# A change to a kernel

A Trainium2 kernel in raw Bass. Each change is traced through the code before it is run; then its result is given, and at the end why.

## The inputs

From the reference program:

~~~python
kernel_name = 'mk_recurrent_d2_jaxref_r8_2f9d27'
~~~

The reference program's inputs, by name, type and shape:

~~~text
L0_attn_x: float32 [2, 1024, 128]
L0_attn_W_dq: float32 [64, 128]
L0_attn_W_uq: float32 [128, 64]
L0_attn_W_dkv: float32 [64, 128]
L0_attn_W_uk: float32 [128, 64]
L0_attn_W_uv: float32 [128, 64]
L0_attn_W_o: float32 [128, 128]
L0_ffn_w_gate: float32 [352, 128]
L0_ffn_w_up: float32 [352, 128]
L0_ffn_w_down: float32 [128, 352]
L1_attn_Wq: float32 [6, 128, 128]
L1_attn_bq: float32 [6, 128]
L1_attn_Wk: float32 [6, 128, 128]
L1_attn_bk: float32 [6, 128]
L1_attn_Wv: float32 [6, 128, 128]
L1_attn_bv: float32 [6, 128]
L1_attn_Wo: float32 [6, 128, 128]
L1_attn_bo: float32 [6, 128]
L1_attn_g1: float32 [6, 128]
L1_attn_be1: float32 [6, 128]
L1_attn_W1: float32 [6, 128, 512]
L1_attn_b1: float32 [6, 512]
L1_attn_W2: float32 [6, 512, 128]
L1_attn_b2: float32 [6, 128]
L1_attn_g2: float32 [6, 128]
L1_attn_be2: float32 [6, 128]
L1_attn_gf: float32 [128]
L1_attn_bf: float32 [128]
L1_ffn_gate_w: float32 [128, 32]
L1_ffn_shared_gate_w: float32 [128, 256]
L1_ffn_shared_up_w: float32 [128, 256]
L1_ffn_shared_down_w: float32 [256, 128]
L1_ffn_routed_gate_w: float32 [32, 128, 256]
L1_ffn_routed_up_w: float32 [32, 128, 256]
L1_ffn_routed_down_w: float32 [32, 256, 128]
~~~

## The kernel

This version passes the check below. Parts that the changes do not touch are left out, as marked.

~~~python
from contextlib import ExitStack
import concourse.bass as bass
from concourse import mybir
F32 = mybir.dt.float32
BF16 = mybir.dt.bfloat16
U32 = mybir.dt.uint32
I32 = mybir.dt.int32
ALU = mybir.AluOpType
ACT = mybir.ActivationFunctionType
X = mybir.AxisListType.X
P = 128
B, T, C = 2, 1024, 128
# ... lines 13 to 36 left out
def pool_constants(pool, g):
    zeroed = 0
    for t, value in ((g.ident, 0.0), (g.minus_half, -0.5), (g.ones16, 1.0), (g.mask_tok, 0.0), (g.mask_key, 0.0), (g.zeros, 0.0),
# ... lines 40 to 43 left out
    pool.affine_select(out=g.ident, in_=g.ident, compare_op=ALU.not_equal, fill=1.0, base=0,
# ... lines 45 to 63 left out
def dve_masks(dve, g):
    dve.wait_ge(g.s_const, 8)
    dve.tensor_copy(g.ident16, g.ident).then_inc(g.s_mask, 1)
    dve.tensor_copy(g.mask_tok16, g.mask_tok).then_inc(g.s_mask, 1)
    dve.tensor_copy(g.mask_key16, g.mask_key).then_inc(g.s_mask, 1)
    dve.tensor_copy(g.block_mask.rearrange("p (h m) -> p h m", m=D),
                    g.head_mask.unsqueeze(2).to_broadcast([P, H, D])).then_inc(g.s_mask, 1)
    dve.tensor_reduce(g.var_mask, g.head_mask.rearrange("p (r v) -> p v r", v=VAR), X, ALU.max).then_inc(g.s_mask, 1)
    dve.wait_ge(g.s_mask, 5)
    dve.tensor_copy(g.quad_mask.rearrange("p (v m) -> p v m", m=D),
                    g.var_mask.unsqueeze(2).to_broadcast([P, VAR, D])).then_inc(g.s_mask, 1)
# ... lines 75 to 100 left out
def attention_and_ffn(nc, g, new_sem, x, a, f):
# ... lines 102 to 112 left out
    PIECES = sorted([(at, "w", n) for n, at in enumerate(W_AT)] + [(at, "x", n) for n, at in enumerate(X_AT)])
# ... lines 114 to 165 left out
    out_normed = new_sem("out_normed")
# ... lines 167 to 219 left out
    with ExitStack() as ctx:
# ... lines 221 to 234 left out
        p2 = [ps(f"p2_{i}", [P, 512]) for i in range(2)]
        po = ps("po", [P, 512])
        ptr = ps("ptr", [P, 4, 4, 32])
# ... lines 238 to 258 left out
        pw = [p1[0][:, 0, :], p1[0][:, 1, :], ptr[:, :, :, :].rearrange("p a b c -> p (a b c)")]
        pp = [p1[1][:, 0, :], p1[1][:, 1, :], p1[0][:, 0, :], p1[0][:, 1, :]]
        pt = [p2[0], p2[1]]
        pv = [po[:, :].rearrange("p (n c) -> p n c", c=C), ptr[:, :, :, :].rearrange("p a b c -> p a (b c)")]
# ... lines 263 to 274 left out
        def pe_weights(pe):
            pe.wait_ge(g.s_const, 1)
            pe.wait_ge(w_loaded, 16 * 6)
            for s, (out, lhs, rhs) in enumerate(steps):
# ... lines 279 to 283 left out
                if rhs is None:
                    pe.transpose(o, lhs[:, :], g.ident).then_inc(w_pe, 1)
                else:
                    pe.matmul(o, lhs[:, :], rhs[:, :], start=True, stop=True).then_inc(w_pe, 1)
        def pe_turn_x(pe, b):
# ... lines 289 to 291 left out
            for k in range(4):
                last = pe.transpose(pt[b % 2][:, P * k:P * k + P], g.xn[:, 4 * b + k, :], g.ident)
# ... lines 294 to 406 left out
        def score_bank(i, n):
            if last(i) and n % 4 >= 2:
                return p1[1][:, n % 4 - 2, :]
            return p2[n % 2]
        def pe_turn_xq(pe, n):
            buf = bank_free(pe, ("xt", 0, n))
            pe.wait_ge(q_done, 1 + PIECES.index((X_AT[n], "x", n)))
            for k in range(2):
                last = pe.transpose(buf[:, 0, P * k:P * k + P], g.xn[:, 2 * n + k, :], g.ident)
            last.then_inc(xt_turned, 1)
        def pe_turn_w(pe, n):
            buf = bank_free(pe, ("wt", 0, n))
            pe.wait_ge(q_done, 1 + PIECES.index((W_AT[(2, 3, 5)[n]], "w", (2, 3, 5)[n])))
            if n < 2:
                for k in range(5 * n, (5, 8)[n]):
                    at = WROWS * (k - 5 * n)
                    last = pe.transpose(buf[:, 0, at:at + WROWS], w_gu[:, C * k:C * k + C], g.ident[0:WROWS, 0:WROWS])
            else:
                for c, (lo, w) in enumerate(CHUNKS):
                    last = pe.transpose(buf[0:w, 0, P * c:P * c + P], w_dn[:, lo:lo + w], g.ident)
# ... lines 427 to 434 left out
        def pe_turn_h(pe, t):
            buf = bank_free(pe, ("turn", 0, t))
            pe.wait_ge(h_quant, t + 1)
            for c, (lo, w) in enumerate(CHUNKS):
                last = pe.transpose(buf[0:w, 0, P * c:P * c + P], hid_q[:, t % 2, lo:lo + w], g.ident)
# ... lines 440 to 447 left out
        def pe_params(pe):
            buf = bank_free(pe, ("params", 0, 0))
            pe.wait_ge(g.params_cols_in, 16 * 7)
            pe.transpose(buf[:, 0, 0:10 * LAYERS], g.by_row, g.ident[0:10 * LAYERS, 0:10 * LAYERS]).then_inc(params_turned, 1)
        def pe_units(pe, G, sub):
            for kind, i, n in units_at(G, sub):
                if kind == "max":
                    pe_unit(pe, i, n)
                if kind == "top0":
                    pe_max_half(pe, n)
                if kind == "top":
                    pe_max(pe, i)
                if kind == "wt":
                    pe_turn_w(pe, n)
                if kind == "xt":
                    pe_turn_xq(pe, n)
                if kind == "up":
                    pe_up(pe, n)
                if kind == "turn":
                    pe_turn_h(pe, n)
                if kind == "down":
                    pe_down(pe, n)
                if kind == "params":
                    pe_params(pe)
        def pe_unread(pe, bank, n):
            for _ in range(n):
                pe.matmul(bank, g.ident16, g.ident16.unsqueeze(1).to_broadcast([P, 4, P]), start=True, stop=True)
        def pe_unit(pe, i, u):
            qt, heads = UNITS[u]
            pe_unread(pe, ptr[:, :, :, :].rearrange("p k r m -> p k (r m)"), UNREAD.get((i, u), 0))
            buf = bank_free(pe, ("max", i, u))
            if u == 0:
                after(pe, packed, i, PACKED, 0)
            keys = (qt + 1) * P
            for n, h in enumerate(heads):
                for lo in range(0, keys, 512):
                    w = min(512, keys - lo)
                    bank = n + lo // 512
                    diag = lo + w == keys
                    last = pe.matmul(buf[:, bank, 0:w], q_at(i, h, qt * P, P, KROWS), k_at(i, h, lo, w, KROWS),
                                     start=True, stop=not diag)
                    if diag:
                        last = pe.matmul(buf[:, bank, w - P:w], g.ident16, g.mask_tok16, start=False, stop=True)
            last.then_inc(sc1_ready, 1)
        def pe_max_half(pe, f):
            pe_unread(pe, ptr[:, :, :, :].rearrange("p k r m -> p k (r m)"), 5)
            buf = bank_free(pe, ("top0", 0, f))
            pe.wait_ge(sc1_reduced, (LOW, NU)[f])
            pe.transpose(buf[0:16, 0, 0:P], rowmax[:, f, :, :].rearrange("p r t -> p (r t)"), g.ident).then_inc(max0_turned, 1)
        def pe_max(pe, i):
            buf = bank_free(pe, ("top", i, 0))
            after(pe, sc1_reduced, i, NU, NU)
            pe.transpose(buf[0:32, 0, 0:P], rowmax[:, :, :, :].rearrange("p f r t -> p (f r t)"), g.ident).then_inc(max_turned, 1)
        def pe_scores(pe, i, s, r):
            q, kt = STEPS[s]
            j = max(0, kt - 4 * q)
            n = 4 * s + r
            if not last(i) or n < 2:
                after(pe, exp_done, i, 4 * NS, n - 1)
            elif n < 4:
                released(pe, LAST_USER[1])
            else:
                after(pe, exp_done, i, 4 * NS, n - 3)
            bank = score_bank(i, n)
            done = pe.matmul(bank[:, P * j:512], k_at(i, r, kt * P, P), q_at(i, r, 512 * q + P * j, 512 - P * j),
                             start=True, stop=kt < 4 * q)
            if kt >= 4 * q:
                done = pe.matmul(bank[:, P * j:P * j + P], g.ident16, g.mask_key16, start=False, stop=True)
            done.then_inc(sc2_ready, 1)
        def pe_values(pe, i, s):
            q, kt = STEPS[s]
            j = max(0, kt - 4 * q)
            if s == 0:
                after(pe, v_staged, i, 1, 5)
            if kt == 0:
                after(pe, out_kept, i, 2, q)
            for r in range(4):
                after(pe, exp_done, i, 4 * NS, 4 * s + r + 1)
                last = pe.matmul(po[32 * r:32 * r + 32, P * j:512], v_now[i % 2][:, r, kt, :], probs[:, 4 * (s % 2) + r, P * j:512],
                                 start=kt == 0, stop=kt == 4 * q + 3)
            last.then_inc(pv_done, 1)
        def pe_turn(pe, i, q):
            after(pe, out_kept, i, 2, q + 1)
            after(pe, out_normed, i, 2, q)
            for k in range(4):
# ... lines 533 to 538 stand in the diff
                pe_units(pe, NS * i + s, -1)
                if first(i) and s in (0, 4):
                    pe.wait_ge(max0_row, (16, 32)[s // 4])
                pe_scores(pe, i, s, 0)
                pe_scores(pe, i, s, 1)
                pe_units(pe, NS * i + s, 0)
                if s > 0:
                    pe_values(pe, i, s - 1)
                if s == 4 and not first(i):
                    pe_turn(pe, i - 1, 1)
                if s == 8:
                    pe_turn(pe, i, 0)
                pe_scores(pe, i, s, 2)
                pe_units(pe, NS * i + s, 1)
                pe_scores(pe, i, s, 3)
                pe_units(pe, NS * i + s, 2)
            pe_values(pe, i, NS - 1)
        def act_units(act, G):
            for kind, _, n in units_at(G, 0):
                if kind == "xt":
                    act.wait_ge(xt_turned, n + 1)
                    act.activation(x_qt[:, XQ * n:XQ * n + XQ], bank_of(("xt", 0, n))[:, 0, 0:XQ], ACT.Copy).then_inc(x_staged, 1)
                if kind == "wt":
                    buf = bank_of(("wt", 0, n))
                    act.wait_ge(wt_turned, n + 1)
                    if n < 2:
                        lo, hi = (0, 5 * WROWS, 8 * WROWS)[n:n + 2]
                        act.activation(wt_gu[:, lo:hi], buf[:, 0, 0:hi - lo], ACT.Copy).then_inc(wt_kept, 1)
                    else:
                        act.activation(wt_dn[:, 0:2, :].rearrange("p c n -> p (c n)"), buf[:, 0, 0:2 * P], ACT.Copy)
                        act.activation(wt_dn[0:96, 2, :], buf[0:96, 0, 2 * P:3 * P], ACT.Copy).then_inc(wt_kept, 1)
                if kind == "up":
                    act.wait_ge(gu_ready, n + 1)
                    if n >= 2:
                        act.wait_ge(h_made, n - 1)
                    act.activation(silu[:, n % 2, :], bank_of(("up", 0, n))[:, 0, 0:FF], ACT.Silu).then_inc(silu_done, 1)
                if kind == "turn":
                    buf = bank_of(("turn", 0, n))
                    act.wait_ge(h_turned, n + 1)
                    if n >= 2:
                        act.wait_ge(y_ready, n - 1)
                    act.activation(hid_t[:, n % 2, 0:2, :].rearrange("p c n -> p (c n)"), buf[:, 0, 0:2 * P], ACT.Copy).then_inc(h_kept, 1)
                    act.activation(hid_t[0:96, n % 2, 2, :], buf[0:96, 0, 2 * P:3 * P], ACT.Copy).then_inc(h_kept, 1)
                if kind == "down":
                    act.wait_ge(y_ready, n + 1)
                    act.activation(g.gate[:, C * n:C * n + C], bank_of(("down", 0, n))[:, 0, 0:C], ACT.Copy).then_inc(y_kept, 1)
                if kind == "params":
                    pt_cols = bank_of(("params", 0, 0))[:, 0, 0:10 * LAYERS]
                    act.wait_ge(params_turned, 1)
                    act.activation(g.cols, pt_cols, ACT.Copy)
                    act.activation(g.cols_neg, pt_cols[:, 0:2 * LAYERS], ACT.Copy, scale=-1.0)
                    act.activation(g.cols_up, pt_cols[:, 0:2 * LAYERS], ACT.Identity, bias=g.ones[:, 0:1]).then_inc(params_kept, 1)
            if G in UP_AT[1:]:
                act_silu(act, UP_AT.index(G) - 1)
        def act_silu(act, b):
            here = g.gate[:, 4 * C * b:4 * C * b + 4 * C]
            act.wait_ge(y_kept, 4 * b + 4)
            act.activation(here, here, ACT.Silu).then_inc(y_silu, 1)
        def act_item(act, i):
            for s, (q, kt) in enumerate(STEPS):
                j = max(0, kt - 4 * q)
                for r in range(4):
                    n = 4 * s + r
                    after(act, sc2_ready, i, 4 * NS, n + 1)
                    if r == 0:
                        after(act, pv_done, i, NS, s - 1)
                    act.activation(probs[:, 4 * (s % 2) + r, P * j:512], score_bank(i, n)[:, P * j:512], ACT.Exp).then_inc(exp_done, 1)
                    if r == 1:
                        act_units(act, NS * i + s)
                if s == 0 and not first(i):
                    act_keep(act, i - 1, 1)
                if s == 4:
                    act_keep(act, i, 0)
        def act_keep(act, i, q):
            after(act, pv_done, i, NS, 4 if q == 0 else NS)
            after(act, out_turned, i, 2, q)
            act.activation(out_t[:, :], po[:, :], ACT.Copy).then_inc(out_kept, 1)
        def dve_unit(dve, i, u):
            qt, heads = UNITS[u]
            h, n, keys = heads[0], len(heads), (qt + 1) * P
# ... lines 619 to 659 left out
        def dve_norm(dve, i, q):
            after(dve, out_turned, i, 2, q + 1)
            if q == 1:
                after(dve, out_normed, i, 2, 1)
            else:
                after(dve, out_normed, i, 2, 0)
            dve.reciprocal(rden[:, :, :], ptr[:, :, :, D]).then_inc(out_link, 1)
            after(dve, out_link, i, 2, q + 1)
            for k in range(4):
                last = dve.tensor_tensor(g.attn[:, (i * TB + 4 * q + k) * 32:(i * TB + 4 * q + k + 1) * 32].rearrange("p (r m) -> p r m", m=D),
                                         ptr[:, k, :, 0:D], rden[:, k, :].unsqueeze(2).to_broadcast([P, 4, D]), ALU.mult)
            last.then_inc(out_normed, 1)
# ... lines 672 to 685 left out
        def dve_piece_scale(dve, p):
            _, kind, n = PIECES[p]
# ... lines 688 to 698 left out
        def pool_piece_norm(pool, p):
            _, kind, n = PIECES[p]
# ... lines 701 to 703 left out
            pool.tensor_tensor(three(xq_work[0:rows, 0:width]), three(here),
                               xq_inv[0:rows, 0:width // FB].unsqueeze(2).to_broadcast([rows, width // FB, FB]), ALU.mult).then_inc(q_normed, 1)
        def dve_piece_round(dve, p):
            _, kind, n = PIECES[p]
# ... lines 708 to 715 left out
        def pool_piece_dequant(pool, p):
            _, kind, n = PIECES[p]
# ... lines 718 to 720 left out
            pool.tensor_tensor(three(here), three(xq_work[0:rows, 0:width]),
                               xq_scale[0:rows, 0:width // FB].unsqueeze(2).to_broadcast([rows, width // FB, FB]), ALU.mult).then_inc(q_done, 1)
        def spread(t, n):
            return t[:, n % 2, :].unsqueeze(2).to_broadcast([P, FF // FB, FB])
# ... lines 725 to 755 left out
        def dve_sum(dve, b):
# ... lines 757 to 761 left out
            after(dve, out_normed, 4 * seq + 3, 2, half + 1)
# ... lines 763 to 777 left out
        def dve_quantise(dve, G, half):
            for p, (at, _, _) in enumerate(PIECES):
# ... lines 780 to 811 left out
        def pool_item(pool, i):
            for s in range(NS):
# ... lines 814 to 816 left out
                for p, (at, _, _) in enumerate(PIECES):
# ... lines 818 to 826 left out
                if G - 1 in SUM_AT:
                    pool_rstd1(pool, SUM_AT.index(G - 1))
        def max_to_pack(sp, i, f, done):
            dst = g.qpack[KROWS:SROWS, i % PACK_RING * 4 * T:(i % PACK_RING + 1) * 4 * T]
            sp.dma_start(dst.rearrange("p (r f n) -> p r f n", r=4, f=2)[:, :, f, :],
                         g.max_dram[2 * i + f].rearrange("p (r t) q -> p r (t q)", r=4)).then_inc(done, 16)
        def sp_max_half(sp, f):
            sp.wait_ge(max0_split, f + 1)
            sp.dma_start(g.max_dram[f].rearrange("p n q -> n p q"), max_part[0:16, :, :]).then_inc(max0_stored, 16)
            sp.wait_ge(max0_stored, 16 * f + 16)
            max_to_pack(sp, 0, f, max0_row)
        def sp_max(sp, i):
            after(sp, max_split, i - 1, 1, 1)
            for f in range(2):
                sp.dma_start(g.max_dram[2 * i + f].rearrange("p n q -> n p q"), max_part[16 * f:16 * f + 16, :, :]).then_inc(max_stored, 16)
            after(sp, max_stored, i - 1, 32, 32)
            for f in range(2):
                max_to_pack(sp, i, f, max_row)
        def pool_stage(pool, i):
            after(pool, pv_done, i, NS, -NS)
            pool.tensor_copy(v_now[i % 2][:, :, :, 0:D].rearrange("p r t m -> p (r t) m"),
                             g.v_aug[:, i * 4 * TB * D:(i + 1) * 4 * TB * D].rearrange("p (a m) -> p a m", m=D)).then_inc(v_staged, 1)
        with nc.Block() as block:
            @block.sync
            def _(sp):
                for b in range(4):
                    sp.dma_start(g.x[:, 4 * b:4 * b + 4, :], x[:, 4 * b:4 * b + 4, :]).then_inc(x_in[b], 16)
                sp.dma_start(w_gu[:, 0:4 * C].rearrange("p (g k) -> p g k", k=C), f.w_gate.rearrange("(g p) k -> p g k", p=WROWS)).then_inc(fw_in, 16)
                sp.dma_start(w_gu[:, 4 * C:8 * C].rearrange("p (g k) -> p g k", k=C), f.w_up.rearrange("(g p) k -> p g k", p=WROWS)).then_inc(fw_in, 16)
                sp.dma_start(w_dn[:, :], f.w_down).then_inc(fw_in, 16)
                sp.wait_ge(g.s_zero, 3)
                sp.dma_start(g.kpack[KROWS:SROWS, :].rearrange("p (r n) -> p r n", n=512),
                             g.ones16.unsqueeze(1).to_broadcast([3, PACK_RING * 4 * T // 512, 512])).then_inc(ones_in, 16)
                sp_stores(sp, 0)
                sp.wait_ge(stored[0], 16 * 6)
                pack(sp, g, 0, packed_first, range(0, 6))
                sp_stores(sp, 1)
                pack(sp, g, 1, packed, range(0, 3))
                sp_max_half(sp, 0)
                pack(sp, g, 1, packed, range(3, 9))
                sp_max_half(sp, 1)
                for i in range(ITEMS):
                    if not first(i):
                        sp_max(sp, i)
                    if i + 2 < ITEMS:
                        if i + 2 == 4:
                            sp.wait_ge(stored[1], 16 * 6)
                        sp.wait_ge(packed, PACKED * (i + 1))
                        after(sp, sc2_ready, i, 4 * NS, (3 - PACK_RING) * 4 * NS)
                        pack(sp, g, i + 2, packed)
                    if i == 2:
                        load_transformer_params(sp, g, f.next)
                    if i == 3:
                        clear_slots(sp, g)
                sp.wait_ge(max0_row, 32)
                sp.wait_ge(max_row, 32 * (ITEMS - 1))
            @block.tensor
            def _(pe):
                pe_weights(pe)
                pe.wait_ge(w_kept, len(steps))
                pe_turn_x(pe, 0)
                pe_turn_x(pe, 1)
                pe_project(pe, 0)
                pe_project(pe, 1)
                pe_turn_x(pe, 2)
                pe_turn_x(pe, 3)
                pe_project(pe, 2)
                pe_project(pe, 3)
                pe.wait_ge(g.s_mask, 3)
                pe_unread(pe, p2[0][:, :].rearrange("p (k n) -> p k n", n=P), 18)
                pe.wait_ge(rest1, 8)
                pe.wait_ge(vkept, NQ)
                pe.wait_ge(packed_first, PACKED - 16 * 6)
                pe.wait_ge(packed_pool, 16 * 6)
                for u in range(LOW):
                    pe_unit(pe, 0, u)
                pe_max_half(pe, 0)
                for u in range(LOW, REST[0][0]):
                    pe_unit(pe, 0, u)
                pe.wait_ge(ones_in, 16)
# ... lines 907 to 912 stand in the diff
                    act.dma_start(t[:, :], src).then_inc(w_loaded, 16)
                act_weights(act)
                act_turned_x(act, 0)
                act_turned_x(act, 1)
                act_parts(act, 0)
                act_values(act, 0)
                act_values(act, 1)
                act_turned_x(act, 2)
                act_turned_x(act, 3)
                act_parts(act, 1)
                act.wait_ge(stored[0], 16 * 6)
                act_values(act, 2)
                act_values(act, 3)
                act.wait_ge(stored[1], 16 * 6)
                for i in range(ITEMS):
                    act_item(act, i)
                act_keep(act, ITEMS - 1, 1)
                act_silu(act, 3)
            @block.vector
            def _(dve):
                dve_stats(dve, 0)
                dve_stats(dve, 1)
                dve_normed(dve, 0)
                dve_normed(dve, 1)
                dve_stats(dve, 2)
                dve_stats(dve, 3)
                dve_parts(dve, 0)
                dve_normed(dve, 2)
                dve_normed(dve, 3)
                dve_parts(dve, 1)
                dve_masks(dve, g)
                for u in range(LOW):
                    dve_unit(dve, 0, u)
                dve_max_half(dve, 0)
                for u in range(LOW, REST[0][0]):
                    dve_unit(dve, 0, u)
                for i in range(ITEMS):
                    dve_item(dve, i)
                dve_norm(dve, ITEMS - 1, 1)
                dve_sum(dve, 3)
                dve_sum_normed(dve, 3)
            @block.gpsimd
            def _(pool):
                pool_constants(pool, g)
                for b in range(4):
                    pool_rstd0(pool, b)
                pool_masks(pool, g)
                for v in v_now:
                    pool.memset(v[:, :, :, D:D + 1], 1.0).then_inc(v_staged, 1)
                    pool.memset(v[:, :, :, D + 1:], 0.0).then_inc(v_staged, 1)
                pool.wait_ge(ones_in, 16)
                pool.wait_ge(stored[0], 16 * 6)
                pack(pool, g, 0, packed_pool, range(6, 9))
                pool.wait_ge(vkept, NQ)
                pool_stage(pool, 0)
                for i in range(ITEMS):
                    pool_item(pool, i)
                pool.memset(g.eps, ATT_EPS)
                pool.wait_ge(g.params_rows_in, 16 * 9)
                pool.tensor_tensor(g.rows[:, 3, :], g.rows[:, 3, :], g.b2_rows, ALU.add)
                pool_rstd1(pool, 3)
LAYERS = 6
DFF = 512
CH = 64
NCH = 512 // CH
ATT_EPS = 1e-6
VAR = 4
DVE_VARS, ACT_VARS, POOL_VARS = [0, 1], [2], [3]
G1, BE1, G2, BE2 = (LAYERS * n for n in range(2, 6))
B1 = LAYERS * 6
def transformer_and_mixture(nc, g, new_sem, a):
    s = Shared()
    s.flip_ready = new_sem("lt_flip_ready")
    s.flip_kept = new_sem("lt_flip_kept")
    s.flip_turned = new_sem("lt_flip_turned")
    s.x_ready = new_sem("lt_x_ready")
    s.xt_ready = new_sem("lt_xt_ready")
    s.wa_in = new_sem("lt_wa_in")
    s.wb1_in = new_sem("lt_wb1_in")
    s.wb2_in = new_sem("lt_wb2_in")
# ... lines 993 to 1039 left out
    s.xb_done = new_sem("lt_xb_done")
# ... lines 1041 to 1092 left out
    with ExitStack() as ctx:
# ... lines 1094 to 1147 left out
        pj = [ps("pj0"), ps("pj1")]
        pa = ps("pa", (P, 2, 512))
        pn, pst = ps("pn"), ps("pst")
        pb = [ps("pb0"), ps("pb1")]
        p_gu, p_x, p_d = pj, [pa[:, 0, :], pa[:, 1, :]], [pn, pst]
        def pe_project_q(pe, l, k):
# ... lines 1154 to 1158 left out
            pe.matmul(pj[0][:, :], wq[:, :], x_t[:, k, :], start=True, stop=True).then_inc(s.proj_q, 1)
        def pe_project_k(pe, l, k):
            t = l * 4 + k
            after(pe, s.ln_done, t, 1, 0)
            pe.matmul(pj[1][:, :], wk[:, :], x_t[:, k, :], start=True, stop=True).then_inc(s.proj_k, 1)
        def pe_values(pe, l, k):
            t = l * 4 + k
            after(pe, s.q_done, t, 1, 1)
            for ch in range(NCH):
                for par in range(2):
                    last = pe.matmul(pj[0][64 * par:64 * par + 64, CH * ch:CH * ch + CH], x_t[:, k, CH * ch:CH * ch + CH],
                                     wv[:, :].rearrange("c (q a m) -> c q a m", a=2, m=D)[:, :, par, :], start=True, stop=True)
            last.then_inc(s.v_proj, 1)
        def pe_keys(pe, l, k):
# ... lines 1173 to 1176 left out
            for half in range(2):
                for c in range(4):
                    ch = 4 * half + c
                    last = pe.transpose(pj[half][0:64, P * c:P * c + P], k_t[k % 2][:, CH * ch:CH * ch + CH], g.ident)
                last.then_inc(s.kd_turned, 1)
        def pe_den(pe, l, k):
# ... lines 1183 to 1185 left out
            pe.matmul(pj[1][:, :], g.block_mask, qk_c[:, :], start=True, stop=True).then_inc(s.den_ready, 1)
# ... lines 1187 to 1222 left out
        def pe_update(pe, l, k, ch):
            t = l * 4 + k
            if ch == 0:
                after(pe, s.kd_kept, t, 2, 2)
                after(pe, s.st_kept, t, NCH, 0)
                if HALF(k) == 1:
                    for r in range(4):
                        rows_ = slice(32 * r, 32 * r + 32)
                        pe.matmul(pst[rows_, 0:32], g.ident[rows_, rows_], carry[rows_, SEQ(k), :], start=True, stop=False, skip_group_check=True)
            else:
                after(pe, s.st_kept, t, NCH, ch)
            for r in range(4):
                v = v_st[k % 2][:, ch, r, :, :]
                v = bass.AP(v.tensor, v.offset, [v.ap[0], [32 + 2 * D, 2], [1, 2 * D]])
                last = pe.matmul(pst[32 * r:32 * r + 32, 0:32].rearrange("p (w m) -> p w m", w=2), k_d[k % 2][:, ch, 32 * r:32 * r + 32], v,
                                 start=ch == 0 and HALF(k) == 0, stop=True, skip_group_check=True)
            last.then_inc(s.st_ready, 1)
        def pe_out(pe, l, k):
            t = l * 4 + k
            if k == 0:
                after(pe, s.wb1_in, l, 32, 32)
            after(pe, s.y_done, t, 1, 1)
            after(pe, s.r2_done, t, 1, 0)
            for j in range(4):
                last = pe.matmul(pb[0][:, P * j:P * j + P], y_t[:, P * j:P * j + P], wo[:, :], start=True, stop=True)
            last.then_inc(s.o_ready, 1)
        def pe_turn(pe, l, k, xh_done, bank_free, per, c, done):
            t = l * 4 + k
            after(pe, xh_done, t, 4, 4)
            if bank_free is s.xt_ready:
                pe.wait_ge(s.xt_ready, min(t + 4, 4 * LAYERS))
            else:
                after(pe, bank_free, t, per, c)
            for j in range(4):
                last = pe.transpose(pb[1][:, P * j:P * j + P], xh[:, j, :], g.ident)
            last.then_inc(done, 1)
        def pe_up(pe, l, k, c):
            t = l * 4 + k
            if c == 0:
                after(pe, s.y1t_done, t, 1, 1)
                after(pe, s.r1_done, t, 1, 1)
            if c >= 2:
                after(pe, s.gelu_done, t, 4, c - 1)
            pe.matmul(pb[c % 2][:, :], w1[:, P * c:P * c + P], y1_t[:, :], start=True, stop=True).then_inc(s.h_ready, 1)
        def pe_down(pe, l, k, j):
            t = l * 4 + k
            if j == 0:
                if k == 0:
                    after(pe, s.wb2_in, l, 16, 16)
                after(pe, s.gelu_done, t, 4, 4)
            for c in range(4):
                last = pe.matmul(pb[0][:, P * j:P * j + P], h_t[:, c, P * j:P * j + P], w2[:, c, :], start=c == 0, stop=c == 3)
            if j == 3:
                last.then_inc(s.f_ready, 1)
        flips = [pj[0], pj[1], pn, pst]
        xn_banks = [pa[:, 0, :], pa[:, 1, :], pn, pst]
        def pe_first_flip(pe, k):
            for j in range(4):
                n = TB * SEQ(k) + TB - 1 - (4 * HALF(k) + j)
                last = pe.matmul(flips[k][:, P * j:P * j + P], g.rev, g.xn[:, n, :], start=True, stop=True)
            last.then_inc(s.flip_ready, 1)
        def pe_first_turn(pe, k):
            pe.wait_ge(s.flip_kept, k + 1)
            if k >= 2:
                pe.wait_ge(s.xt_ready, k - 1)
            for j in range(4):
                last = pe.transpose(pb[k % 2][:, P * j:P * j + P], x_tok[:, k, j, :], g.ident)
            last.then_inc(s.flip_turned, 1)
        def pe_route_turn(pe, b):
            if b >= 2:
                pe.wait_ge(s.flip_kept, b + 1)
            for j in range(4):
                last = pe.transpose(xn_banks[b][:, P * j:P * j + P], g.xn[:, 4 * b + j, :], g.ident)
            last.then_inc(r.xn_turned, 1)
        def pe_route_gate(pe, ch):
            if ch == 0:
                pe.wait_ge(r.xn_kept, 4)
                pe.wait_ge(r.small_in, 64)
                pe.wait_ge(s.xt_ready, 3)
            for n in range(4 * ch, 4 * ch + 4):
                last = pe.matmul(pb[0][:, E * n:E * n + E], xn_t[:, P * n:P * n + P], gate_w[:, :], start=True, stop=True)
            if ch == 3:
                last.then_inc(r.logits_ready, 1)
        def pe_route_counts(pe):
            pe.wait_ge(r.one_hot_done, 1)
            pe.wait_ge(r.iota_done, 4)
            one = one_hot[:, :, :].rearrange("p a b -> p (a b)")
            pe.matmul(pb[0][:, :], earlier[:, :], one, start=True, stop=True)
            pe.matmul(pb[1][:, :], g.ones, one, start=True, stop=True).then_inc(r.counts_ready, 1)
        def pe_slot(pe, i1, i2, i3, i4):
# ... lines 1313 to 1318 stand in the diff
                    pe_attend(pe, *i2, ch - 1)
                if i2 and ch < NCH:
                    pe_scores(pe, *i2, ch, 1)
                if i2 and ch > 0:
                    pe_update(pe, *i2, ch - 1)
                if i2 == (0, 0) and ch < 4:
                    pe_route_gate(pe, ch)
                if ch == 0:
                    if i2:
                        pe_den(pe, *i2)
                    if i4:
                        for j in range(4):
                            pe_down(pe, *i4, j)
                    if i1:
                        pe_project_q(pe, *i1)
                if ch == 1 and i3:
                    pe_out(pe, *i3)
                if ch == 2 and i1:
                    pe_project_k(pe, *i1)
                if ch == 3 and i4 and i4[0] < LAYERS - 1:
                    pe_turn(pe, *i4, s.xh2_done, s.gelu_done, 4, 4, s.t2_done)
                if ch == 4 and i1:
                    pe_values(pe, *i1)
                if ch == 5 and i3:
                    pe_turn(pe, *i3, s.xh1_done, s.xt_ready, 1, 4, s.t1_done)
                if ch == 6:
                    if i1:
                        pe_keys(pe, *i1)
                    if i3:
                        pe_up(pe, *i3, 0)
                if ch == 7 and i3:
                    pe_up(pe, *i3, 1)
                if ch == 8 and i2 == (0, 0):
                    pe_route_counts(pe)
                if ch == 8 and i3:
                    pe_up(pe, *i3, 2)
                    pe_up(pe, *i3, 3)
        def act_feature(act, l, k, n):
            t = l * 4 + k
            ready, done = ((s.proj_q, s.q_done), (s.proj_k, s.k_done))[n]
            after(act, ready, t, 1, 1)
            after(act, done, t, 1, 0)
            at = LAYERS * n + l
            act.activation(expo[:, n, :], pj[n][:, :], ACT.Relu, bias=g.cols_neg[:, at:at + 1], scale=-1.0).then_inc(s.relu_done, 1)
            after(act, s.relu_done, t, 2, n + 1)
            act.activation(expo[:, n, :], expo[:, n, :], ACT.Exp, scale=-1.0).then_inc(s.qk_exp, 1)
        def mask_q(eng, op, l, k, v, done):
            after(eng, s.q_done, l * 4 + k, 1, 1)
            after(eng, s.a_ready, l * 4 + k, NCH, -NCH)
            if v in POOL_VARS:
                carry_waits(eng, g.carried)
            last = op(qz[k % 2][:, v, :], q_t[k % 2][:, :], g.var_mask[:, v:v + 1])
            if v in (POOL_VARS[-1], ACT_VARS[-1], DVE_VARS[-1]):
                last.then_inc(done, 1)
        def act_keys(act, l, k):
            t = l * 4 + k
            for half in range(2):
                after(act, s.kd_turned, t, 2, half + 1)
                after(act, s.st_ready, t, NCH, -NCH)
                for par in range(2):
                    last = act.activation(k_d[k % 2][64 * par:64 * par + 64, 4 * half:4 * half + 4, :].rearrange("p c f -> p (c f)"),
                                          pj[half][0:64, :], ACT.Copy)
                last.then_inc(s.kd_kept, 1)
        def act_den(act, l, k):
            t = l * 4 + k
            after(act, s.den_ready, t, 1, 1)
            after(act, s.y_done, t, 1, 0)
            act.activation(r_den[:, :], pj[1][:, :], ACT.Ln, bias=g.eps[:, 0:1]).then_inc(s.ln_done, 1)
            after(act, s.ln_done, t, 1, 1)
            act.activation(r_den[:, :], r_den[:, :], ACT.Exp, scale=-1.0).then_inc(s.rden_done, 1)
        def act_turned(act, l, k, ready, out, gain, shift, done):
            t = l * 4 + k
            after(act, ready, t, 1, 1)
            act.activation(out, pb[1][:, :], ACT.Identity, bias=g.cols[:, shift + l:shift + l + 1], scale=g.cols[:, gain + l:gain + l + 1]).then_inc(done, 1)
        def act_gelu(act, l, k, c):
            t = l * 4 + k
            after(act, s.h_ready, t, 4, c + 1)
            after(act, s.f_ready, t, 1, 0)
            act.activation(h_t[:, c, :], pb[c % 2][:, :], ACT.Gelu, bias=g.cols[:, B1 + 4 * l + c:B1 + 4 * l + c + 1]).then_inc(s.gelu_done, 1)
        def act_first_flip(act, k):
            act.wait_ge(s.flip_ready, k + 1)
            act.activation(x_tok[:, k, :, :].rearrange("p n c -> p (n c)"), flips[k][:, :], ACT.Copy).then_inc(s.flip_kept, 1)
        def act_first_turned(act, k):
            act.wait_ge(s.flip_turned, k + 1)
            act.activation(x_t[:, k, :], pb[k % 2][:, :], ACT.Copy).then_inc(s.xt_ready, 1)
# ... lines 1404 to 1406 left out
        def act_route(act, t):
            if t == 0:
                act.wait_ge(r.counts_ready, 1)
                act.activation(n_earlier[:, :, :].rearrange("p a b -> p (a b)"), pb[0][:, :], ACT.Copy).then_inc(r.counts_kept, 1)
                act.activation(n_tile[:, :, :].rearrange("p a b -> p (a b)"), pb[1][:, :], ACT.Copy).then_inc(r.counts_kept, 1)
# ... lines 1412 to 1418 left out
        def act_slot(act, i1, i2, i3, i4):
            mask = lambda o, i, m: act.activation(o, i, ACT.Copy, scale=m)
            if i2:
                act_den(act, *i2)
# ... lines 1423 to 1425 left out
            if i4 and i4[0] < LAYERS - 1:
# ... lines 1427 to 1436 left out
            if i2:
                act_route(act, 4 * i2[0] + i2[1])
# ... lines 1439 to 1442 left out
        def dve_feature(dve, l, k, n):
# ... lines 1444 to 1447 left out
            at = LAYERS * n + l
            dve.scalar_tensor_tensor(out[k % 2][:, :], pj[n][:, :], g.cols_up[:, at:at + 1], expo[:, n, :], ALU.add, ALU.max).then_inc(done, 1)
        def dve_values(dve, l, k):
# ... lines 1451 to 1458 left out
            for par in range(2):
# ... lines 1460 to 1463 left out
                dve.tensor_tensor(out, four(pj[0]), four(bv_now), ALU.add).then_inc(s.v_kept, 1)
        def dve_sum_keys(dve, l, k):
# ... lines 1466 to 1468 left out
            dve.tensor_tensor_scan(k_cum[:, k, :], g.ones[:, 0:1].to_broadcast([C, 512]), k_t[k % 2][:, :], start, ALU.mult, ALU.add).then_inc(s.scan_done, 1)
# ... lines 1470 to 1475 left out
        def dve_chunk(dve, l, k, ch):
# ... lines 1477 to 1479 left out
            dve.tensor_tensor(a_m[:, ch % 2, :, :, :, :].rearrange("p b s w i -> p b (s w) i"),
                              pa[:, :, 0:VAR * CH].rearrange("p r (v i) -> p r v i", i=CH),
                              g.tri_incl.unsqueeze(1).unsqueeze(1).to_broadcast([P, 2, VAR, CH]), ALU.mult).then_inc(s.a_masked, 1)
# ... lines 1483 to 1493 left out
        def dve_residual(dve, l, k, ready, residual_ready, residual, r_done, used, c):
# ... lines 1495 to 1498 left out
            dve.tensor_tensor(res[:, :, :].rearrange("p n c -> p (n c)"), pb[0][:, :], residual, ALU.add).then_inc(r_done, 1)
# ... lines 1500 to 1519 left out
        def dve_out_norm(dve, l, k):
            turned = 0 if l * 4 + k <= 4 * LAYERS - 4 else 4 * LAYERS - 4 - (l * 4 + k)
# ... lines 1522 to 1534 left out
        def dve_route_top(dve, ch):
            wide = [P, NT, E]
            logit = pb[0][:, :].rearrange("p (n e) -> p n e", e=E)
# ... lines 1538 to 1541 left out
            if ch == 5:
                dve.wait_ge(r.top_done, 1)
                link(dve, dve.tensor_tensor(one_hot[:, :, :], logit, top[:, :].unsqueeze(2).to_broadcast(wide), ALU.is_equal))
            if ch == 6:
                link(dve, dve.tensor_tensor(one_hot[:, :, :], one_hot[:, :, :], place[:, :].unsqueeze(1).to_broadcast(wide), ALU.mult))
            if ch == 6:
                link(dve, dve.tensor_reduce(slot_f[:, :], one_hot[:, :, :], X, ALU.max))
            if ch == 7:
                dve.tensor_tensor(one_hot[:, :, :], one_hot[:, :, :], slot_f[:, :].unsqueeze(2).to_broadcast(wide),
                                  ALU.is_equal).then_inc(r.one_hot_done, 1)
        def dve_route(dve, t, ch):
# ... lines 1553 to 1574 left out
            if t == 3 and ch == 1:
                link(dve, dve.tensor_tensor(rank[:, :, :], rank[:, :, :], base[:, :].unsqueeze(1).to_broadcast(wide), ALU.add))
# ... lines 1577 to 1581 left out
            if t == 4 and ch == 5:
                link(dve, dve.tensor_tensor(is_past[:, :, :], tiles_end[:, :].unsqueeze(1).to_broadcast(tall),
                                            number[:, :].unsqueeze(2).to_broadcast(tall), ALU.is_le))
# ... lines 1585 to 1588 left out
        def dve_slot(dve, i1, i2, i3, i4):
            mask = lambda o, i, m: dve.tensor_scalar(o, i, m, None, ALU.mult)
            for ch in range(NCH + 1):
                if i2 and ch < NCH:
                    dve_chunk(dve, *i2, ch)
                if i2 and ch > 0:
                    dve_state(dve, *i2, ch - 1)
                if i2:
                    dve_route(dve, 4 * i2[0] + i2[1], ch)
# ... lines 1598 to 1632 left out
            if i2:
                dve_attended(dve, *i2)
        def row(name, l):
            src = g.rows_f[:, ("gf", "bf").index(name), :] if name[-1] == "f" else g.rows[:, ROWS.index(name), bass.ds(l * C, C)]
            return src.unsqueeze(1).to_broadcast([P, 4, C])
# ... lines 1638 to 1671 left out
        def pool_slot(pool, i1, i2, i3, i4):
# ... lines 1673 to 1685 left out
            if i2:
                pool_bo(pool, *i2)
                pool_route(pool, 4 * i2[0] + i2[1])
# ... lines 1689 to 1695 left out
        def dve_value_bias(dve, l):
            after(dve, s.v_kept, l, 8, 0)
            for par in range(2):
                rows_ = slice(64 * par, 64 * par + 64)
                bias = g.rows[rows_, ROWS.index("bv"), bass.ds(l * C, C)].rearrange("p (q a m) -> p q a m", a=2, m=D)[:, :, par, :]
                dve.tensor_scalar(bv_now[rows_, :].rearrange("p (r q m) -> p r q m", r=NCH, m=D),
                                  bias.unsqueeze(1).to_broadcast([64, NCH, D, D]), 1.0, None, ALU.mult).then_inc(s.ca_now, 1)
# ... lines 1703 to 1712 left out
        def slots(slot, eng):
            def item(l, k, ahead):
                n = k + ahead
                at = (l + n // 4, n % 4)
                if isinstance(l, int) and not 0 <= 4 * at[0] + at[1] < 4 * LAYERS:
# ... lines 1718 to 1722 left out
            for l in range(LAYERS):
                layer(l)
        LAST = 4 * LAYERS
        LAST2, LAST3 = (LAYERS - 1, 2), (LAYERS - 1, 3)
# ... lines 1727 to 1762 left out
        def pe_turn_x(pe, k):
# ... lines 1764 to 1766 left out
            pe.transpose(p_x[k % 2][:, 0:P], xs_buf[:, k % 8, :], g.ident).then_inc(m.x_turned, 1)
# ... lines 1768 to 1794 left out
        def pe_flip(pe, k):
# ... lines 1796 to 1798 left out
            for j in range(4):
                last = pe.matmul(pb[k % 2][:, P * (3 - j):P * (3 - j) + P], g.rev, x_b[:, k, j, :], start=True, stop=True)
# ... lines 1801 to 1817 left out
        def pe_shared(pe):
            for k in range(2 * NQ):
# ... lines 1820 to 1822 left out
                pe.matmul(pj[k % 2][:, :], sg_w[:, P * c:P * c + P], xn_t[:, 512 * b:512 * b + 512], start=True, stop=True)
# ... lines 1824 to 1828 left out
        def pe_shared_down(pe, b):
# ... lines 1830 to 1834 left out
            for n in range(4 * b, 4 * b + 4):
                for c in range(2):
                    last = pe.matmul([pn, pst, pb[0], pb[1]][b][:, C * (n % 4):C * (n % 4) + C],
# ... lines 1838 to 1857 left out
        def act_between(act, k):
# ... lines 1859 to 1863 left out
            for tile in FLIP_AT.get(k, ()):
                act.wait_ge(f.flipped, tile + 1)
                n = TB * SEQ(tile) + TB - 4 * HALF(tile) - 4
                act.activation(g.s1[:, n:n + 4, :].rearrange("p n c -> p (n c)"), pb[tile % 2][:, :], ACT.Copy).then_inc(f.kept, 1)
# ... lines 1868 to 1948 left out
        with nc.Block() as block:
            @block.sync
            def _(sp):
# ... lines 1952 to 1955 left out
                for l in range(1, LAYERS):
# ... lines 1957 to 1964 left out
            def _(pe):
# ... lines 1966 to 1989 left out
            def _(act):
# ... lines 1991 to 2012 left out
                for k in range(2 * NQ):
                    b, c = k // 2, k % 2
                    act.wait_ge(f.s_up, k + 1)
                    act.activation(hs_t[:, c, 512 * b:512 * b + 512], pj[k % 2][:, :], ACT.Silu).then_inc(f.s_silu, 1)
# ... lines 2017 to 2021 left out
            def _(dve):
# ... lines 2023 to 2042 left out
                for b in range(5):
                    if b < 4:
# ... lines 2045 to 2047 left out
                        dve.tensor_tensor(four, four, [pn, pst, pb[0], pb[1]][b][:, :], ALU.add).then_inc(f.summed, 1)
# ... lines 2049 to 2057 left out
            def _(pool):
# ... lines 2059 to 2093 left out
def load_transformer_params(sp, g, a):
    for n, src in enumerate((a.bq, a.bk, a.g1, a.be1, a.g2, a.be2)):
        sp.dma_start(g.by_row[n * LAYERS:(n + 1) * LAYERS, :], src).then_inc(g.params_cols_in, 16)
    sp.dma_start(g.by_row[6 * LAYERS:10 * LAYERS, :], a.b1.rearrange("l (c p) -> (l c) p", p=P)).then_inc(g.params_cols_in, 16)
    for n, src in enumerate((a.bv, a.bo, a.g1, a.be1, a.g2, a.be2, a.b2)):
        row = g.rows[:, n, :] if n < len(ROWS) else g.b2_rows
        sp.dma_start(row, bass.AP(src.tensor, src.offset, [[0, P], [1, LAYERS * C]])).then_inc(g.params_rows_in, 16)
# ... lines 2101 to 2108 left out
def clear_slots(sp, g):
    for k in range(NK // 8):
        sp.dma_start(g.xs_dram[8 * P * k:8 * P * k + 8 * P, :].rearrange("(p j) c -> p j c", p=P),
                     g.zeros.unsqueeze(1).to_broadcast([P, 8, C])).then_inc(g.slots_cleared, 16)
def recurrent_two_layer_kernel(nc, x, W_dq, W_uq, W_dkv, W_uk, W_uv, W_o, ffn_w_gate, ffn_w_up, ffn_w_down,
# ... lines 2114 to 2116 left out
    with ExitStack() as ctx:
# ... lines 2118 to 2122 left out
        g.ident = sb(ctx, "ident", [P, P])[:, :]
# ... lines 2124 to 2139 left out
        g.rows = sb(ctx, "rows", [P, len(ROWS), LAYERS * C])[:, :, :]
        g.rows_f = sb(ctx, "rows_f", [P, 2, C])[:, :, :]
        g.cols = sb(ctx, "cols", [C, 10 * LAYERS])[:, :]
        g.cols_neg, g.cols_up = sb(ctx, "cols_neg", [C, 2 * LAYERS])[:, :], sb(ctx, "cols_up", [C, 2 * LAYERS])[:, :]
# ... lines 2144 to 2148 left out
        with ExitStack() as inner:
            g.gate = sb(inner, "gate", [P, NT * C])[:, :]
            g.by_row = sb(inner, "params_by_row", [10 * LAYERS, C])[:, :]
            g.b2_rows = sb(inner, "b2_rows", [P, LAYERS * C])[:, :]
            with ExitStack() as scope:
                g.mask_tok, g.mask_key = sb(scope, "mask_tok", [P, P])[:, :], sb(scope, "mask_key", [P, P])[:, :]
                g.ident16, g.ones16 = sb(scope, "ident16", [P, P], BF16)[:, :], sb(scope, "ones16", [3, 512], BF16)[:, :]
# ... lines 2156 to 2202 left out
~~~

## The check

Each version is built for the chip and then run in the instruction-level simulator with its race detector on. The run must end, and the outputs must be finite and agree with the reference within bounds. A version can fail by a data race, a semaphore race, a deadlock, NaN or inf, wrong values, a read of memory that it has not written, or a refusal by the build. The simulator fills memory that was never written with NaN and refuses most reads of bytes that still belong to an earlier tile.

## Change 1, to the kernel above

~~~diff
--- before.py
+++ after.py
@@ -533,6 +533,9 @@
                 last = pe.transpose(ptr[:, k, :, :].rearrange("p r m -> p (r m)"), out_t[:, P * k:P * k + P], g.ident)
             last.then_inc(out_turned, 1)
         def pe_item(pe, i):
+            if i == 1:
+                pe.wait_ge(out_normed, 1)
+                pe_unread(pe, ptr[:, :, :, :].rearrange("p k r m -> p k (r m)"), 4)
             if not first(i):
                 after(pe, max_row, i - 1, 32, 32)
             for s in range(NS):
@@ -907,6 +910,7 @@
                 for i in range(ITEMS):
                     pe_item(pe, i)
                 pe_turn(pe, ITEMS - 1, 1)
+                pe_unread(pe, p2[0][:, :].rearrange("p (k n) -> p k n", n=P), 28)
             @block.scalar
             def _(act):
                 for t, src in ((w_uq, a.W_uq), (w_o, a.W_o), (w_dq, a.W_dq), (w_dkv, a.W_dkv), (w_uv, a.W_uv), (w_uk, a.W_uk)):
@@ -1313,6 +1317,10 @@
             if i3 == (0, 0):
                 pe.wait_ge(r.counts_kept, 2)
             for ch in range(NCH + 1):
+                if i2 == (LAYERS - 1, 3) and ch in (3, 4, 5):
+                    for _ in range((6, 2, 2)[ch - 3]):
+                        pe.matmul(pj[1][:, :].rearrange("p (k n) -> p k n", n=P), g.ident16,
+                                  g.ident16.unsqueeze(1).to_broadcast([P, 4, P]), start=True, stop=True)
                 if i2 and ch < NCH:
                     pe_scores(pe, *i2, ch, 0)
                 if i2 and ch > 0:
~~~

### Trace

1. Hunks in order.
 - `pe_item`, i == 1: adds `wait_ge(out_normed, 1)` and four matmuls into the whole `ptr` bank, reading `g.ident16`.
 - End of the first tensor block: 28 matmuls into `p2[0]`, reading `g.ident16`.
 - `pe_slot` of `transformer_and_mixture`, `i2 == (5, 3)`: 6, 2 and 2 matmuls at ch 3, 4, 5 into `pj[1]`, reading `g.ident16`. No wait, no increment.

2. Legality. Each matmul has a bf16 stationary [128,128], a bf16 moving [128,4,128] and 512 fp32 output columns, which is one 2 KiB bank. The Trainium skill's PSUM page allows one bank per matmul. Every one has start=True, so no partial sum is extended.

3. Hunk 1, who reads `ptr`? `pe_turn(pe, 0, 0)` at s == 8 writes it. `dve_norm(0, 0)` reads it with `reciprocal` and four `tensor_tensor`, the last of which does `then_inc(out_normed, 1)`. Value 1 therefore means item 0's first half has been read. The next useful write is `pe_turn(0, 1)` at item 1, s == 4, which waits for 2*0+1 = 1 as well and writes with fresh transposes. Filler data is overwritten before `dve_norm(0, 1)` waits for out_turned 2. No WAR remains there.

4. Can the earlier wait hang? The value needs out_turned 1, which is issued in item 0 at s == 8, before the new wait. Only DVE's position matters: `dve_item` is left out. Printed lines show no DVE dependency on item 1 ahead of `dve_norm(0, 0)`, so no cycle can be established.

5. Hunk 2, is `p2[0]` still being read? In the last item, `score_bank` gives `p2[n % 2]` for n % 4 < 2, so n = 44 is the last use of `p2[0]` by scores. `pe_values(pe, i, NS - 1)` waits `exp_done` up to 4*11+3+1 = 48 of that item, so the Exp that read n = 44 is over. The remaining unit users sit in the left-out bank tables. After the block `p2` has no printed reader, and the scores side closes.

6. Hunk 3, which items live in the slot with i2 = (5, 3), t = 23? `item` drops anything outside 0..23, so i1, which would be 24, is absent. i3 = (5, 2) and i4 = (5, 1). The order on the tensor queue at ch 0 is scores, `pe_den(5, 3)`, then `pe_down` for i4. `pe_den` does `pe.matmul(pj[1][:, :], g.block_mask, ...)` with `then_inc(s.den_ready, 1)`.

7. Who reads `pj[1]` next? `act_den` waits den_ready 24 and y_done 23, then `act.activation(r_den[:, :], pj[1][:, :], ACT.Ln, ...)` with `then_inc(s.ln_done, 1)`, giving ln_done 24. A new write into `pj[1]` must be behind ln_done 24.

8. In ordinary slots the next writer is `pe_project_k` at ch 2, whose `after(pe, s.ln_done, t, 1, 0)` with t = 24 would wait for exactly 24. Here `if ch == 2 and i1` is false, so that wait is missing, and the filler has none.

9. Could another wait before ch 3 imply it? `pe_out(5, 2)` at ch 1 waits y_done 23, the previous item's y, and r2_done 22, a DVE residual of i4. `pe_down` waits i4's gelus, from the earlier slot. `pe_update` 0 and 1 wait kd_kept for item 23, produced ahead, and st_kept. `s.rden_done` follows the Ln, but no printed PE line before ch 3 waits on it. DVE's chunk work reads `pa` and masks, not the denominator. `pe_scores`, `pe_attend` and `dve_state` bodies are left out, so a hidden link is not excluded; yet the explicit ln_done wait in `pe_project_k` indicates that two chunks of this work do not carry it.

10. So ACT reading `pj[1]` and PE writing it at ch 3 are unordered. Distance in the queue is not completion order. The same bank and quadrants are touched, which the Trainium skill's PSUM page names a collision when both coincide; otherwise the Ln may take filler data.

11. Second place: who owns the bytes of `g.ident16`? It is allocated in `scope`, nested in `inner`, with the attention-only masks. No printed transformer line uses it; these use `g.ident`, `g.rev` and `g.block_mask`. The call site is left out. If `scope` has closed, the bytes can belong to transformer tensors that other engines write, adding a further unordered access or stale bytes. If it is still open, the read is good. This stays conditional.

12. After ch 5, `pj[1]` has no `pe_keys` in this slot since i1 is absent. Later `pe_expert_up` writes with start=True, so filler contents do not leak.

13. Weighing: hunks 1 and 2 rest on out_normed 1 and exp_done 48. Hunk 3 lacks the ln_done 24 wait, and its stationary operand may be out of scope. The forecast is a data race on `pj[1]`, or on the bytes once held by `ident16`.

Verdict before the run: it fails with a data race (chance of passing: 19 in 100).

### Result

The version failed with a data race.

~~~text
RaceCondition: Single-core race (core 0)
READ(g_ident16) without proper synchronization with prior op WRITE(lt_x_b) which is Pool instruction #309, but this READ is only synchronized with Pool instructions through #308.
Prior Instruction I-20977 :  PL TensorTensor out=[dt.float32@lt_x_b_set+1024:[[2048, 128], [1, 512]]] in=[dt.float32@lt_x_tok_set+1024:[[2048, 128], [1, 512]], dt.float32@g_rows_set+1408:[[4608, 128], [0, 4], [1, 128]]] op=AluOpType.add  update:S[lt_xb_done]++1
Current Instruction I-14722 :  PE Matmult out=[dt.float32@lt_pj1_set:[[512, 128], [1, 512]]] in=[dt.bfloat16@g_ident16_set:[[128, 128], [0, 4], [1, 128]], dt.bfloat16@g_ident16_set:[[128, 128], [1, 128]]] start_tensor_calc=True stop_tensor_calc=True tile_size=(128, 128) tile_position=(0, 0) 
~~~

## Trying a fix

Step 11 found it: I-14722 reads `g_ident16`, whose bytes likely became `lt_x_b`; Pool write I-20977 is #309, the read synchronized through #308. The operands must outlive `scope`: `g.ident`. Steps 7 to 10 found a second gap, `ln_done` 24, supplied also.

~~~diff
--- before.py
+++ after.py
@@ -1319,7 +1319,8 @@
             for ch in range(NCH + 1):
                 if i2 == (LAYERS - 1, 3) and ch in (3, 4, 5):
+                    pe.wait_ge(s.ln_done, 4 * LAYERS)
                     for _ in range((6, 2, 2)[ch - 3]):
-                        pe.matmul(pj[1][:, :].rearrange("p (k n) -> p k n", n=P), g.ident16,
-                                  g.ident16.unsqueeze(1).to_broadcast([P, 4, P]), start=True, stop=True)
+                        pe.matmul(pj[1][:, :].rearrange("p (k n) -> p k n", n=P), g.ident,
+                                  g.ident.unsqueeze(1).to_broadcast([P, 4, P]), start=True, stop=True)
                 if i2 and ch < NCH:
                     pe_scores(pe, *i2, ch, 0)
~~~

`g.ident` is allocated in the outer `ctx` and read by the printed transposes of this phase, so no Pool write to its bytes is expected. The wait for 24 puts the filler behind the Ln of item 23, which needs only `den_ready` from ch 0 and `y_done` 23, so no cycle appears. An fp32 operand with a broadcast dimension still fills one bank. A left-out use of `pj[1]` in this slot is the main remaining risk, and a small one. Chance of passing: 88 in 100.

The patched version passed the check.

The run confirms `g.ident` as a cure for the reported fault in the simulator; the patched version was not run on a chip. Whether `ln_done` 24 was needed stays open: "found a second gap" guesses at left-out lines, where step 9 says "not excluded". "needs only" omits ACT's earlier queue. The filler gives up its bf16 operands and any overlap with that Ln. No run tested the other hunks alone.

## Why change 1 failed

The message decides it: it sets the filler's read of `g_ident16` against a Pool write to `lt_x_b`, so the two share bytes, and the read is ordered behind Pool #308 but not behind #309. A read and another engine's write of the same bytes need an order between them, by a wait or a chain of waits, whatever name the buffer had before. Before the change, the printed transformer lines used `g.ident`, `g.rev` and `g.block_mask` instead.

On a chip the result is likely unharmed: the tensor engine only reads those bytes, and the product is filler that `pe_expert_up` overwrites with start=True.

On a chip. Only the checker objects to this; by the code and the pages no harm to the result on a chip follows (not run).

The trace in hindsight. Step 11 holds the real cause, but kept it conditional because the call site is left out; the message settles it. The trace ranked another pair first. Step 10, "unordered", is unproven rather than refuted: step 9 admits that `pe_scores`, `pe_attend` and `dve_state` are left out, and argues from the wait in `pe_project_k`. The patched version changes the operand and adds that wait at once, so its pass does not test step 10. Steps 3 and 5 hold as far as the printed lines go, since the bank tables are left out; the patched version keeps the first two hunks, and the check accepts them there.

To carry over. When filler work is added in a later phase, check in which `ExitStack` each operand was allocated, and whether a later tensor's writer on another engine is ordered after the read, even if the result is discarded.
